# A change to a kernel

A Trainium2 kernel in Tile. Each change is traced through the code before it is run; then its result is given, and at the end why.

## The inputs

From the reference program:

~~~python
kernel_name = 'mk_flamingo_gated_d1_seqx_r8_ee8ec2'
~~~

The reference program's inputs, by name, type and shape:

~~~text
x: float32 [32, 128, 128]
ctx_1024: float32 [32, 128, 128]
g_xattn: float32 [1]
g_ffn: float32 [1]
L0_xattn_Wqkv: float32 [128, 384]
L0_xattn_bqkv: float32 [384]
L0_xattn_Wqkv_aux: float32 [128, 384]
L0_xattn_bqkv_aux: float32 [384]
L0_xattn_Wo: float32 [128, 128]
L0_xattn_bo: float32 [128]
L0_xattn_g: float32 [16]
L0_ffn_gate_w: float32 [64, 128]
L0_ffn_gate_bias: float32 [64]
L0_ffn_We_gate: float32 [64, 128, 64]
L0_ffn_We_up: float32 [64, 128, 64]
L0_ffn_We_down: float32 [64, 64, 128]
L0_ffn_Ws_gate: float32 [128, 64]
L0_ffn_Ws_up: float32 [128, 64]
L0_ffn_Ws_down: float32 [64, 128]
~~~

## The kernel

This version passes the check below.

~~~python
import math
from contextlib import ExitStack
import concourse.bass as bass
import concourse.tile as tile
from concourse import mybir
from concourse.bass import ts
from concourse.masks import make_identity
from concourse._compat import with_exitstack
F32 = mybir.dt.float32
AF = mybir.ActivationFunctionType
ALU = mybir.AluOpType
AX = mybir.AxisListType
PSUM = bass.MemoryType.PSUM
P = 128
H = 16
DH = 8
SLOT = 32
MX = 2 * DH
BG = 4
E = 64
F = 64
NPAIR = E // 2
PQ = 4
NG, TG, TOPK = 8, 4, 8
ROUTE_SCALE = 2.5
BIG = 3.0e38
EPS = 1e-5
@with_exitstack
def gated_block_kernel(
    ctx: ExitStack,
    tc: tile.TileContext,
    x: bass.AP,
    ctx_1024: bass.AP,
    g_xattn: bass.AP,
    g_ffn: bass.AP,
    Wqkv: bass.AP,
    bqkv: bass.AP,
    Wqkv_aux: bass.AP,
    bqkv_aux: bass.AP,
    Wo: bass.AP,
    bo: bass.AP,
    g_head: bass.AP,
    gate_w: bass.AP,
    gate_bias: bass.AP,
    We_gate: bass.AP,
    We_up: bass.AP,
    We_down: bass.AP,
    Ws_gate: bass.AP,
    Ws_up: bass.AP,
    Ws_down: bass.AP,
    out: bass.AP,
):
    nc = tc.nc
    B, S, D = x.shape
    NBLK = B // BG
    TB = BG * S
    const = ctx.enter_context(tc.tile_pool(name="const", bufs=1))
    keep = ctx.enter_context(tc.tile_pool(name="keep", bufs=1))
    dram = ctx.enter_context(tc.tile_pool(name="dram", bufs=1, space=bass.MemoryType.DRAM))
    ictx = ExitStack()
    init = ictx.enter_context(tc.tile_pool(name="init", bufs=1))
    x_sb = []
    for bg in range(NBLK):
        t = keep.tile([P, BG, D], F32, tag=f"x{bg}", name=f"x{bg}")
        x_sb.append(t)
        nc.sync.dma_start(out=t, in_=x[bg * BG : (bg + 1) * BG].rearrange("b t d -> t b d"))
    wqkv_sb = const.tile([P, 3 * D], F32, name="wqkv_sb")
    nc.scalar.dma_start(out=wqkv_sb, in_=Wqkv)
    wqkva_sb = const.tile([P, 3 * D], F32, name="wqkva_sb")
    nc.scalar.dma_start(out=wqkva_sb, in_=Wqkv_aux)
    wo_sb = const.tile([P, D], F32, name="wo_sb")
    for r in range(2):
        for g in range(4):
            p0, h0 = r * 64 + g * MX, g * SLOT + r * MX
            nc.scalar.dma_start(out=wo_sb[p0 : p0 + MX, :], in_=Wo[h0 : h0 + MX, :])
    gw_sb = init.tile([E, D], F32, name="gw_sb")
    nc.scalar.dma_start(out=gw_sb, in_=gate_w)
    brow = init.tile([1, 2, 3 * D], F32, name="brow")
    nc.scalar.dma_start(out=brow[:, 0, :], in_=bqkv.unsqueeze(0))
    nc.scalar.dma_start(out=brow[:, 1, :], in_=bqkv_aux.unsqueeze(0))
    def load_rows(src, n, name, pool=const):
        t = pool.tile([P, n], F32, name=name)
        nc.scalar.dma_start(out=t, in_=src.partition_broadcast(P))
        return t
    gx = load_rows(g_xattn, 1, "gx", init)
    gf = load_rows(g_ffn, 1, "gf", init)
    gh = load_rows(g_head, H, "gh", init)
    bv_bc = load_rows(bqkv[2 * D : 3 * D], D, "bv_bc", init)
    bva_bc = load_rows(bqkv_aux[2 * D : 3 * D], D, "bva_bc", init)
    bo_bc = load_rows(bo, D, "bo_bc", init)
    gb_bc = load_rows(gate_bias, E, "gb_bc")
    wg_sb = keep.tile([P, E, F], F32, name="wg_sb")
    wu_sb = keep.tile([P, E, F], F32, name="wu_sb")
    wd_sb = keep.tile([P, NPAIR, D], F32, name="wd_sb")
    wsg_sb = keep.tile([P, F], F32, name="wsg_sb")
    wsu_sb = keep.tile([P, F], F32, name="wsu_sb")
    wsd_sb = keep.tile([F, D], F32, name="wsd_sb")
    def load_expert_weights(step):
        e0, e1 = step * E // NBLK, (step + 1) * E // NBLK
        p0, p1 = e0 // 2, e1 // 2
        nc.gpsimd.dma_start(out=wg_sb[:, e0:e1, :], in_=We_gate[e0:e1].rearrange("e d f -> d e f"))
        nc.gpsimd.dma_start(out=wu_sb[:, e0:e1, :], in_=We_up[e0:e1].rearrange("e d f -> d e f"))
        nc.gpsimd.dma_start(
            out=wd_sb[:, p0:p1, :],
            in_=We_down[e0:e1].rearrange("(p e) f d -> (e f) p d", e=2),
        )
        if step == 0:
            nc.gpsimd.dma_start(out=wsg_sb, in_=Ws_gate)
            nc.gpsimd.dma_start(out=wsu_sb, in_=Ws_up)
            nc.gpsimd.dma_start(out=wsd_sb, in_=Ws_down)
    ident = const.tile([P, P], F32, name="ident")
    make_identity(nc, ident)
    one = init.tile([1, 1], F32, name="one")
    nc.gpsimd.memset(one, 1.0)
    eps_t = const.tile([P, 1], F32, name="eps_t")
    nc.gpsimd.memset(eps_t, EPS)
    mhalf = const.tile([P, BG], F32, name="mhalf")
    nc.gpsimd.memset(mhalf, -0.5)
    lower = const.tile([P, NG, NG], F32, name="lower")
    nc.gpsimd.memset(lower, 1.0)
    nc.gpsimd.affine_select(
        out=lower,
        in_=lower,
        compare_op=ALU.is_gt,
        fill=0.0,
        base=0,
        pattern=[[1, NG], [-1, NG]],
        channel_multiplier=0,
    )
    tgx = const.tile([P, 1], F32, name="tgx")
    nc.scalar.activation(tgx, gx, AF.Tanh)
    tgf = const.tile([P, 1], F32, name="tgf")
    nc.scalar.activation(tgf, gf, AF.Tanh)
    gcoef = init.tile([P, 2, H], F32, name="gcoef")
    nc.scalar.activation(gcoef[:, 1, :], gh, AF.Sigmoid)
    nc.vector.tensor_scalar(gcoef[:, 0, :], gcoef[:, 1, :], -1.0, 1.0, ALU.mult, ALU.add)
    wv_sb = const.tile([P, 2, D], F32, name="wv_sb")
    for kind, w in enumerate((wqkv_sb, wqkva_sb)):
        nc.vector.tensor_tensor(
            wv_sb[:, kind].rearrange("p (h e) -> p h e", e=DH),
            w[:, 2 * D : 3 * D].rearrange("p (h e) -> p h e", e=DH),
            gcoef[:, kind, :].unsqueeze(2).to_broadcast([P, H, DH]),
            ALU.mult,
        )
    nc.vector.tensor_scalar(wo_sb, wo_sb, tgx, None, ALU.mult)
    cv = init.tile([P, 2, 2, 4, MX], F32, name="cv")
    for kind, bias in enumerate((bv_bc, bva_bc)):
        for r in range(2):
            nc.vector.tensor_tensor(
                cv[:, kind, r].rearrange("p g (j e) -> p g j e", e=DH),
                bias.rearrange("p (g r j e) -> p r g j e", r=2, j=2, e=DH)[:, r],
                gcoef[:, kind, :]
                .rearrange("p (g r j) -> p r g j", r=2, j=2)[:, r]
                .unsqueeze(3)
                .to_broadcast([P, 4, 2, DH]),
                ALU.mult,
            )
    cvs = init.tile([P, D], F32, name="cvs")
    nc.vector.tensor_tensor(
        cvs,
        cv[:, 0].rearrange("p r g e -> p (r g e)"),
        cv[:, 1].rearrange("p r g e -> p (r g e)"),
        ALU.add,
    )
    wpad = const.tile([P, 3, 2, 4, SLOT], F32, name="wpad")
    nc.gpsimd.memset(wpad, 0.0)
    bpad = init.tile([1, 3, 2, 4, SLOT], F32, name="bpad")
    nc.gpsimd.memset(bpad, 0.0)
    nc.gpsimd.memset(bpad[:, 1:3, :, :, MX : MX + 1], 1.0)
    for n, (w, br, off) in enumerate(((wqkv_sb, 0, 0), (wqkv_sb, 0, D), (wqkva_sb, 1, D))):
        nc.vector.tensor_copy(
            wpad[:, n, :, :, 0:MX],
            w[:, off : off + D].rearrange("p (g r e) -> p r g e", r=2, e=MX),
        )
        nc.vector.tensor_copy(
            bpad[:, n, :, :, 0:MX],
            brow[:, br, off : off + D].rearrange("p (g r e) -> p r g e", r=2, e=MX),
        )
    blk = init.tile([P, H, DH], F32, name="blk")
    nc.gpsimd.memset(blk, 1.0)
    for base, step, mult in ((0, -DH, 1), (DH - 1, DH, -1)):
        nc.gpsimd.affine_select(
            out=blk,
            in_=blk,
            compare_op=ALU.is_ge,
            fill=0.0,
            base=base,
            pattern=[[step, H], [0, DH]],
            channel_multiplier=mult,
        )
    mask = const.tile([P, 4], F32, name="mask")
    nc.vector.tensor_reduce(
        mask, blk[:, :, 0].rearrange("p (g j) -> p j g", j=4), AX.X, ALU.add
    )
    bcol = const.tile([P, 3, 2], F32, name="bcol")
    gwT = const.tile([P, E], F32, name="gwT")
    tgbo = const.tile([P, D], F32, name="tgbo")
    with tc.tile_pool(name="ps_init", bufs=1, space=PSUM) as psi:
        bps = psi.tile([P, 6], F32, name="bps")
        for n in range(3):
            for r in range(2):
                nc.tensor.matmul(
                    bps[:, n * 2 + r : n * 2 + r + 1],
                    bpad[:, n, r].rearrange("p g e -> p (g e)"),
                    one,
                    start=True,
                    stop=True,
                )
        nc.vector.tensor_copy(bcol.rearrange("p n r -> p (n r)"), bps)
        gps = psi.tile([P, E], F32, name="gps")
        nc.tensor.transpose(gps, gw_sb, ident[:E, :E])
        nc.vector.tensor_copy(gwT, gps)
        cps = psi.tile([P, D], F32, name="cps")
        nc.tensor.transpose(cps, cvs, ident)
        cvT = init.tile([P, D], F32, name="cvT")
        nc.vector.tensor_copy(cvT, cps)
        bops = psi.tile([P, D], F32, name="bops")
        nc.tensor.matmul(bops, cvT, wo_sb, start=True, stop=True)
        nc.vector.scalar_tensor_tensor(tgbo, bo_bc, tgx, bops, ALU.mult, ALU.add)
    ictx.close()
    def ln_stats(pool, src, mv):
        st = pool.tile([P, nc.vector.BN_STATS_DIM], F32, tag="bnst", name="bnst", bufs=4)
        nc.vector.bn_stats(st, src)
        nc.vector.bn_aggr(mv, st)
    def ln_rstd(mv, rstd):
        nc.scalar.activation(rstd, mv[:, :, 1], AF.Sqrt, bias=eps_t)
        nc.vector.reciprocal(rstd, rstd)
    mv2 = [keep.tile([P, BG, 2], F32, tag=f"mv2_{i}", name=f"mv2_{i}") for i in range(NBLK)]
    rs2 = [keep.tile([P, BG], F32, tag=f"rs2_{i}", name=f"rs2_{i}") for i in range(NBLK)]
    with ExitStack() as actx:
        fix = actx.enter_context(tc.tile_pool(name="fix", bufs=1))
        lp = actx.enter_context(tc.tile_pool(name="lp", bufs=2))
        work = actx.enter_context(tc.tile_pool(name="work", bufs=2))
        ps_s = actx.enter_context(tc.tile_pool(name="ps_s", bufs=3, space=PSUM))
        ps_m = actx.enter_context(tc.tile_pool(name="ps_m", bufs=2, space=PSUM))
        vpads = [
            [fix.tile([P, BG, 4, 4, SLOT], F32, tag=f"v{n}_{kind}", name=f"v{n}_{kind}") for kind in range(2)]
            for n in range(2)
        ]
        for pair in vpads:
            for t in pair:
                nc.gpsimd.memset(t, 0.0)
                tv = t.rearrange("p i g (r j) e -> p (i g r) j e", j=2)
                for j in range(2):
                    nc.gpsimd.memset(tv[:, :, j, MX + j : MX + j + 1], 1.0)
        nmpads = [fix.tile([P, 4, 4, SLOT], F32, tag=f"nm{n}", name=f"nm{n}") for n in range(3)]
        for t in nmpads:
            nc.gpsimd.memset(t, 0.0)
        def bank(name):
            return ps_m.tile([P, 512], F32, tag="m", name=name)
        def banks(name):
            return ps_s.tile([P, 2, 512], F32, tag="s", name=name)
        groups = {}
        halves = {}
        def prepare(bg):
            ctx_sb = lp.tile([P, BG, D], F32, tag="ctx", name=f"ctx{bg}")
            nc.sync.dma_start(
                out=ctx_sb, in_=ctx_1024[bg * BG : (bg + 1) * BG].rearrange("b t d -> t b d")
            )
            load_expert_weights(bg)
            mv = lp.tile([P, BG, 2], F32, tag="mv", name=f"mv{bg}")
            rs = lp.tile([P, BG], F32, tag="rs", name=f"rs{bg}")
            for i in range(BG):
                ln_stats(work, x_sb[bg][:, i, :], mv[:, i, :])
                if i == 1:
                    yield
            nc.gpsimd.tensor_scalar(rs, mv[:, :, 1], EPS, None, ALU.add)
            nc.gpsimd.tensor_tensor(rs, rs, mhalf, ALU.pow)
            xn = lp.tile([P, BG, D], F32, tag="xn", name=f"xn{bg}", bufs=1)
            for i in range(BG):
                nc.gpsimd.tensor_scalar(
                    xn[:, i, :],
                    x_sb[bg][:, i, :],
                    mv[:, i, 0:1],
                    rs[:, i : i + 1],
                    ALU.subtract,
                    ALU.mult,
                )
            yield
            tp = banks(f"tp{bg}")
            for n, src in enumerate((xn, ctx_sb)):
                for i in range(BG):
                    nc.tensor.transpose(tp[:, n, ts(i, P)], src[:, i, :], ident)
            srcT = lp.tile([P, 2, TB], F32, tag="srcT", name=f"srcT{bg}", bufs=1)
            nc.scalar.copy(srcT, tp)
            nc.gpsimd.tensor_tensor(
                x_sb[bg], x_sb[bg], tgbo.unsqueeze(1).to_broadcast([P, BG, D]), ALU.add
            )
            yield
            qkk = [
                lp.tile([P, 2, TB], F32, tag=f"qk{n}", name=f"qk{bg}_{n}") for n in range(3)
            ]
            for n, kind in enumerate((0, 0, 1)):
                pp = banks(f"pp{bg}_{n}")
                for r in range(2):
                    nc.tensor.matmul(
                        pp[:, r],
                        wpad[:, n, r].rearrange("p g e -> p (g e)"),
                        srcT[:, kind],
                        start=True,
                        stop=True,
                    )
                    nc.scalar.activation(
                        qkk[n][:, r], pp[:, r], AF.Identity, bias=bcol[:, n, r : r + 1]
                    )
                yield
            vs = vpads[bg % 2]
            vp = banks(f"vp{bg}")
            for kind in range(2):
                for i in range(BG):
                    nc.tensor.matmul(
                        vp[:, kind, ts(i, D)],
                        srcT[:, kind, ts(i, P)],
                        wv_sb[:, kind],
                        start=True,
                        stop=True,
                    )
                v4 = vp[:, kind].rearrange("p (ig r j e) -> p ig r j e", r=2, j=2, e=DH)
                o4 = vs[kind].rearrange("p i g (r j) e -> p (i g) r j e", j=2)
                for j in range(2):
                    nc.scalar.copy(
                        o4[:, :, :, j, j * DH : (j + 1) * DH], v4[:, :, :, j, :]
                    )
                yield
            groups[bg] = (qkk[0], (qkk[1], qkk[2]), vs)
            for h in range(2):
                t = [lp.tile([P, 2, 2, 2 * S], F32, tag=f"bd{n}", name=f"bd{bg}_{h}_{n}") for n in range(3)]
                for n in (1, 0, 2):
                    for j in range(2):
                        nc.gpsimd.tensor_scalar(
                            t[n][:, :, j, :],
                            qkk[n][:, :, ts(h, 2 * S)],
                            mask[:, j : j + 1],
                            None,
                            ALU.mult,
                        )
                    if h == 0 or n == 2:
                        yield
                halves[2 * bg + h] = t
        def unit_parts(u):
            b, kind = divmod(u, 2)
            bg, i = divmod(b, BG)
            q, ks, vs = groups[bg]
            bd = halves[b // 2]
            return b, kind, i, q, ks[kind], vs[kind], bd[0], bd[1 + kind]
        nm_of = {}
        def scores_max(u, gp):
            b, kind, i, q, k, v, qbd, kbd = unit_parts(u)
            nm = nmpads[u % 3]
            sp = ps_s.tile([P, 2, 4, S], F32, tag="s", name=f"sp{u}_{gp}")
            for r in range(2):
                for gg in range(2):
                    p0 = (2 * gp + gg) * SLOT
                    nc.tensor.matmul(
                        sp[:, gg, 2 * r : 2 * r + 2, :],
                        q[p0 : p0 + MX, r, ts(i, S)],
                        kbd[p0 : p0 + MX, r, :, ts(i % 2, S)],
                        start=True,
                        stop=True,
                    )
            nc.vector.tensor_reduce(
                nm[:, :, 2 * gp : 2 * gp + 2, MX].rearrange("p b g -> p g b"),
                sp,
                AX.X,
                ALU.max,
                negate=True,
            )
            nm_of[u] = nm
        qa_of = {}
        def queries(u):
            b, kind, i, q, k, v, qbd, kbd = unit_parts(u)
            nm = nm_of.pop(u)
            nt = bank(f"nt{u}")
            for n in range(4):
                nc.tensor.transpose(
                    nt[:, ts(n, S)], nm[:, n].rearrange("p g e -> p (g e)"), ident
                )
            qa = work.tile([P, 2, 2, S], F32, tag="qa", name=f"qa{u}")
            nc.vector.tensor_tensor(
                qa,
                nt.rearrange("p (r j s) -> p r j s", r=2, j=2),
                qbd[:, :, :, ts(i % 2, S)],
                ALU.add,
            )
            qa_of[u] = qa
        p_of = {}
        def softmax(u):
            b, kind, i, q, k, v, qbd, kbd = unit_parts(u)
            qa = qa_of.pop(u)
            pt = work.tile([P, 4, 4, S], F32, tag="pt", name=f"pt{u}")
            for gp in range(2):
                sp = ps_s.tile([P, 2, 4, S], F32, tag="s", name=f"st{u}_{gp}")
                for r in range(2):
                    for gg in range(2):
                        p0 = (2 * gp + gg) * SLOT
                        nc.tensor.matmul(
                            sp[:, gg, 2 * r : 2 * r + 2, :],
                            k[p0 : p0 + MX + 1, r, ts(i, S)],
                            qa[p0 : p0 + MX + 1, r],
                            start=True,
                            stop=True,
                        )
                nc.scalar.activation(
                    pt[:, 2 * gp : 2 * gp + 2], sp, AF.Exp, scale=1.0 / math.sqrt(DH)
                )
            p_of[u] = pt
        op_of = {}
        def values(u):
            b, kind, i, q, k, v, qbd, kbd = unit_parts(u)
            pt = p_of.pop(u)
            if kind == 0:
                op_of[b] = bank(f"op{b}")
            op = op_of[b].rearrange("p (k r s) -> p k r s", k=2, r=2)
            for r in range(2):
                for j in range(2):
                    for g in range(4):
                        nc.tensor.matmul(
                            op[g * SLOT : (g + 1) * SLOT, kind, r],
                            v[:, i, g, 2 * r + j, :],
                            pt[:, g, 2 * r + j, :],
                            start=j == 0,
                            stop=j == 1,
                        )
            if kind == 0:
                return
            osb = work.tile([P, 4, S], F32, tag="osb", name=f"osb{b}")
            nc.scalar.copy(osb.rearrange("p n s -> p (n s)"), op_of.pop(b))
            return osb
        def divide(b, osb):
            ot = bank(f"ot{b}")
            for n in range(4):
                nc.tensor.transpose(ot[:, ts(n, S)], osb[:, n, :], ident)
            oh = ot.rearrange("p (n e) -> p n e", e=SLOT)
            rd = work.tile([P, H, 2], F32, tag="rd", name=f"rd{b}")
            nc.vector.reciprocal(rd, oh[:, :, MX : MX + 2])
            at = work.tile([P, H, 2, DH], F32, tag="at", name=f"at{b}")
            nc.vector.tensor_tensor(
                at,
                oh[:, :, 0:MX].rearrange("p n (j e) -> p n j e", e=DH),
                rd.unsqueeze(3).to_broadcast([P, H, 2, DH]),
                ALU.mult,
            )
            mix = work.tile([P, D], F32, tag="mix", name=f"mix{b}")
            af = at.rearrange("p n j e -> p (n j e)")
            nc.gpsimd.tensor_tensor(mix, af[:, 0:D], af[:, D : 2 * D], ALU.add)
            return mix
        def project(b, mix):
            bg, i = divmod(b, BG)
            mt = bank(f"mt{b}")
            nc.tensor.transpose(mt[:, 0:S], mix, ident)
            msb = work.tile([P, S], F32, tag="msb", name=f"msb{b}")
            nc.scalar.copy(msb, mt[:, 0:S])
            yp = bank(f"yp{b}")
            nc.tensor.matmul(yp[:, 0:D], msb, wo_sb, start=True, stop=True)
            nc.vector.tensor_tensor(
                x_sb[bg][:, i, :], yp[:, 0:D], x_sb[bg][:, i, :], ALU.add
            )
            ln_stats(work, x_sb[bg][:, i, :], mv2[bg][:, i, :])
        for _ in prepare(0):
            pass
        NU = 2 * B
        steps = iter(())
        got, mixed = None, None
        for u in range(NU + 4):
            if u % (2 * BG) == 0 and u // (2 * BG) + 1 < NBLK:
                for _ in steps:
                    pass
                steps = prepare(u // (2 * BG) + 1)
            if u < NU:
                scores_max(u, 0)
            if 0 <= u - 1 < NU:
                queries(u - 1)
            if u < NU:
                scores_max(u, 1)
            if mixed is not None:
                project(*mixed)
                mixed = None
            if got is not None:
                mixed = (got[0], divide(*got))
                got = None
            next(steps, None)
            if 0 <= u - 1 < NU:
                softmax(u - 1)
            next(steps, None)
            if 0 <= u - 2 < NU:
                osb = values(u - 2)
                if osb is not None:
                    got = ((u - 2) // 2, osb)
            if u % (2 * BG) == 2 * BG - 1:
                for _ in steps:
                    pass
        assert got is None
        if mixed is not None:
            project(*mixed)
    with ExitStack() as mctx:
        fix = mctx.enter_context(tc.tile_pool(name="mfix", bufs=1))
        rt = mctx.enter_context(tc.tile_pool(name="rt", bufs=2))
        cwp = mctx.enter_context(tc.tile_pool(name="cwp", bufs=3))
        hp = mctx.enter_context(tc.tile_pool(name="hp", bufs=3))
        ps_g = mctx.enter_context(tc.tile_pool(name="ps_g", bufs=2, space=PSUM))
        ps_u = mctx.enter_context(tc.tile_pool(name="ps_u", bufs=3, space=PSUM))
        ps_y = mctx.enter_context(tc.tile_pool(name="ps_y", bufs=1, space=PSUM))
        ps_m = mctx.enter_context(tc.tile_pool(name="ps_m2", bufs=2, space=PSUM))
        def bank(name):
            return ps_m.tile([P, 512], F32, tag="m", name=name)
        for t in range(NBLK):
            ln_rstd(mv2[t], rs2[t])
        xT, scores = [], []
        for t in range(NBLK):
            xn = rt.tile([P, BG, D], F32, tag="xn2", name=f"xn2_{t}")
            for i in range(BG):
                nc.vector.tensor_scalar(
                    xn[:, i, :],
                    x_sb[t][:, i, :],
                    mv2[t][:, i, 0:1],
                    rs2[t][:, i : i + 1],
                    ALU.subtract,
                    ALU.mult,
                )
            tp = bank(f"xtp{t}")
            for i in range(BG):
                nc.tensor.transpose(tp[:, ts(i, P)], xn[:, i, :], ident)
            xt = fix.tile([P, TB], F32, tag=f"xT{t}", name=f"xT{t}")
            nc.vector.tensor_copy(xt, tp)
            lg = bank(f"lg{t}")
            for i in range(BG):
                nc.tensor.matmul(lg[:, ts(i, E)], xt[:, ts(i, P)], gwT, start=True, stop=True)
            sc = fix.tile([P, BG, E], F32, tag=f"sc{t}", name=f"sc{t}")
            nc.scalar.activation(sc.rearrange("p t e -> p (t e)"), lg[:, 0 : BG * E], AF.Sigmoid)
            xT.append(xt)
            scores.append(sc)
        w_dram = [
            dram.tile([E, TB], F32, tag=f"wd{t}", name=f"w_dram{t}") for t in range(NBLK)
        ]
        V = nc.vector
        def route(t):
            def new(shape, tag):
                return rt.tile([P, *shape], F32, tag=tag, name=f"{tag}_{t}")
            s = scores[t]
            sb = new([BG, E], "sb")
            V.tensor_tensor(sb, s, gb_bc.unsqueeze(1).to_broadcast([P, BG, E]), ALU.add)
            v = sb.rearrange("p t (g m) -> p (t g) m", g=NG)
            G = BG * NG
            hi, lo = new([G, 4], "hi4"), new([G, 4], "lo4")
            V.tensor_tensor(hi, v[:, :, 0:4], v[:, :, 4:8], ALU.max)
            V.tensor_tensor(lo, v[:, :, 0:4], v[:, :, 4:8], ALU.min)
            yield
            for m in (2, 1):
                h2, l2, mn = new([G, m], f"hi{m}"), new([G, m], f"lo{m}"), new([G, m], f"mn{m}")
                V.tensor_tensor(mn, hi[:, :, 0:m], hi[:, :, m : 2 * m], ALU.min)
                V.tensor_tensor(l2, lo[:, :, 0:m], lo[:, :, m : 2 * m], ALU.max)
                V.tensor_tensor(h2, hi[:, :, 0:m], hi[:, :, m : 2 * m], ALU.max)
                V.tensor_tensor(l2, l2, mn, ALU.max)
                hi, lo = h2, l2
                yield
            gs = new([BG, NG], "gs")
            V.tensor_tensor(
                gs.rearrange("p t g -> p (t g)"), hi[:, :, 0], lo[:, :, 0], ALU.add
            )
            other = gs.unsqueeze(2).to_broadcast([P, BG, NG, NG])
            own = gs.unsqueeze(3).to_broadcast([P, BG, NG, NG])
            gt, eq = new([BG, NG, NG], "gt"), new([BG, NG, NG], "eq")
            V.tensor_tensor(gt, other, own, ALU.is_gt)
            V.tensor_tensor(eq, other, own, ALU.is_equal)
            yield
            V.tensor_tensor(
                eq, eq, lower.unsqueeze(1).to_broadcast([P, BG, NG, NG]), ALU.mult
            )
            V.tensor_tensor(gt, gt, eq, ALU.add)
            yield
            gm = new([G], "gm")
            V.tensor_reduce(gm, gt.rearrange("p t i j -> p (t i) j"), AX.X, ALU.add)
            V.tensor_scalar(gm, gm, float(TG), None, ALU.is_lt)
            pen = new([G], "pen")
            V.tensor_scalar(pen, gm, BIG, -BIG, ALU.mult, ALU.add)
            yield
            mk = new([BG, E], "mk")
            mkg = mk.rearrange("p t (g m) -> p (t g) m", g=NG)
            V.tensor_tensor(mkg, v, gm.unsqueeze(2).to_broadcast([P, G, E // NG]), ALU.mult)
            V.tensor_tensor(mkg, mkg, pen.unsqueeze(2).to_broadcast([P, G, E // NG]), ALU.add)
            yield
            rp = new([BG, E], "rp")
            for i in range(BG):
                top = rt.tile([P, TOPK], F32, tag="top", name=f"top{t}_{i}", bufs=4)
                V.max(top, mk[:, i, :])
                V.match_replace(rp[:, i, :], top, mk[:, i, :], -3.3e38)
                if i % 2:
                    yield
            tw = new([BG, E], "tw")
            V.tensor_tensor(tw, rp, mk, ALU.not_equal)
            V.tensor_tensor(tw, tw, s, ALU.mult)
            yield
            den = new([BG], "den")
            V.tensor_reduce(den, tw, AX.X, ALU.add)
            V.tensor_scalar(den, den, 1e-20, None, ALU.add)
            V.reciprocal(den, den)
            V.tensor_tensor(tw, tw, den.unsqueeze(2).to_broadcast([P, BG, E]), ALU.mult)
            V.tensor_scalar(tw, tw, ROUTE_SCALE, None, ALU.mult)
            yield
            wp = bank(f"wp{t}")
            for i in range(BG):
                nc.tensor.transpose(wp[0:E, ts(i, P)], tw[:, i, :], ident)
            wT = rt.tile([E, TB], F32, tag="wT", name=f"wT{t}")
            nc.scalar.copy(wT, wp[0:E, :])
            nc.sync.dma_start(out=w_dram[t], in_=wT)
        def load_weights(t, n):
            cw = cwp.tile([P, PQ, TB], F32, tag="cw", name=f"cw{t}_{n}")
            rows = w_dram[t].rearrange("(n p e) t -> n e p t", p=PQ, e=2)
            for e in range(2):
                nc.sync.dma_start(
                    out=cw[e * F : (e + 1) * F], in_=rows[n, e].partition_broadcast(F)
                )
            return cw
        def down(t, yp, n, h):
            nc.tensor.matmul(
                yp,
                wd_sb[:, n, :] if n < NPAIR else wsd_sb,
                h if n < NPAIR else h[0:F],
                start=n == 0,
                stop=n == NPAIR,
            )
        def finish(t, yp):
            ysb = hp.tile([P, TB], F32, tag="ysb", name=f"ysb{t}", bufs=2)
            nc.scalar.activation(ysb, yp, AF.Identity, scale=tgf)
            yt = bank(f"yt{t}")
            for i in range(BG):
                nc.tensor.transpose(yt[:, ts(i, P)], ysb[:, ts(i, P)], ident)
            osb = hp.tile([P, BG, D], F32, tag="osb2", name=f"osb2_{t}", bufs=2)
            nc.vector.tensor_tensor(
                osb.rearrange("p t d -> p (t d)"),
                yt,
                x_sb[t].rearrange("p t d -> p (t d)"),
                ALU.add,
            )
            nc.sync.dma_start(
                out=out[t * BG : (t + 1) * BG].rearrange("b t d -> t b d"), in_=osb
            )
        for _ in route(0):
            pass
        LAG = 2
        waiting = []
        cws = {}
        for t in range(NBLK):
            yp = ps_y.tile([P, TB], F32, tag="y", name=f"y{t}")
            steps = route(t + 1) if t + 1 < NBLK else iter(())
            for n in range(NPAIR + 1):
                m = P if n < NPAIR else F
                if n < NPAIR and n % PQ == 0:
                    cws[n // PQ] = load_weights(t, n // PQ)
                gp = ps_g.tile([P, TB], F32, tag="g", name=f"g{t}_{n}")
                up = ps_u.tile([P, TB], F32, tag="u", name=f"u{t}_{n}")
                for dst, wr, ws in ((gp, wg_sb, wsg_sb), (up, wu_sb, wsu_sb)):
                    lhsT = (
                        wr[:, 2 * n : 2 * n + 2, :].rearrange("p e f -> p (e f)")
                        if n < NPAIR
                        else ws
                    )
                    nc.tensor.matmul(dst[0:m], lhsT, xT[t], start=True, stop=True)
                sg = hp.tile([P, TB], F32, tag="sg", name=f"sg{t}_{n}")
                nc.scalar.activation(sg[0:m], gp[0:m], AF.Silu)
                if n < NPAIR:
                    sw = hp.tile([P, TB], F32, tag="sw", name=f"sw{t}_{n}")
                    nc.gpsimd.tensor_tensor(sw, sg, cws[n // PQ][:, n % PQ, :], ALU.mult)
                else:
                    sw = sg
                h = hp.tile([P, TB], F32, tag="h", name=f"h{t}_{n}")
                nc.vector.tensor_tensor(h[0:m], up[0:m], sw[0:m], ALU.mult)
                waiting.append((t, yp, n, h))
                if len(waiting) > LAG:
                    done = waiting.pop(0)
                    down(*done)
                    if done[2] == NPAIR:
                        finish(done[0], done[1])
                next(steps, None)
            for _ in steps:
                pass
        for done in waiting:
            down(*done)
        finish(done[0], done[1])
_INS = [
    "x",
    "ctx_1024",
    "g_xattn",
    "g_ffn",
    "L0_xattn_Wqkv",
    "L0_xattn_bqkv",
    "L0_xattn_Wqkv_aux",
    "L0_xattn_bqkv_aux",
    "L0_xattn_Wo",
    "L0_xattn_bo",
    "L0_xattn_g",
    "L0_ffn_gate_w",
    "L0_ffn_gate_bias",
    "L0_ffn_We_gate",
    "L0_ffn_We_up",
    "L0_ffn_We_down",
    "L0_ffn_Ws_gate",
    "L0_ffn_Ws_up",
    "L0_ffn_Ws_down",
]
_OUTS = [((32, 128, 128), "float32")]
def kernel(**inputs):
    import numpy as _np
    import concourse.bacc as _bacc
    import concourse.tile as _tile
    from concourse import mybir as _mybir
    from concourse.bass_utils import run_bass_kernel_spmd as _run
    nc = _bacc.Bacc("TRN2", target_bir_lowering=False, num_devices=1)
    arrays, args = {}, []
    for name in _INS:
        a = _np.ascontiguousarray(inputs[name])
        arrays[f"in_{name}_dram"] = a
        args.append(
            nc.dram_tensor(
                f"in_{name}_dram", a.shape, _mybir.dt.from_np(a.dtype), kind="ExternalInput"
            ).ap()
        )
    for i, (shape, dtype) in enumerate(_OUTS):
        dt = _mybir.dt.from_np(_np.dtype(dtype))
        args.append(nc.dram_tensor(f"out_{i}_dram", shape, dt, kind="ExternalOutput").ap())
    with _tile.TileContext(nc) as tc:
        gated_block_kernel(tc, *args)
    r = _run(nc, [arrays], core_ids=[0])
    got = tuple(r.results[0][f"out_{i}_dram"] for i in range(len(_OUTS)))
    return got[0]
~~~

## The check

Each version is built for the chip and then run in the instruction-level simulator with its race detector on. The run must end, and the outputs must be finite and agree with the reference within bounds. A version can fail by a data race, a semaphore race, a deadlock, NaN or inf, wrong values, a read of memory that it has not written, or a refusal by the build. The simulator fills memory that was never written with NaN and refuses most reads of bytes that still belong to an earlier tile. Tile gives a tile its slot at its first write; tiles of one tag take their slots in the order in which the code first writes them, while other ready work may be reordered; a deadlock over slots is found when the kernel is built.

## Change 1, to the kernel above

~~~diff
--- before.py
+++ after.py
@@ -277,45 +277,63 @@
                     ALU.mult,
                 )
             yield
-            tp = banks(f"tp{bg}")
+            srcT = lp.tile([P, 2, TB], F32, tag="srcT", name=f"srcT{bg}", bufs=1)
             for n, src in enumerate((xn, ctx_sb)):
+                tp = bank(f"tp{bg}_{n}")
                 for i in range(BG):
-                    nc.tensor.transpose(tp[:, n, ts(i, P)], src[:, i, :], ident)
-            srcT = lp.tile([P, 2, TB], F32, tag="srcT", name=f"srcT{bg}", bufs=1)
-            nc.scalar.copy(srcT, tp)
-            nc.gpsimd.tensor_tensor(
-                x_sb[bg], x_sb[bg], tgbo.unsqueeze(1).to_broadcast([P, BG, D]), ALU.add
-            )
-            yield
+                    nc.tensor.transpose(tp[:, ts(i, P)], src[:, i, :], ident)
+                nc.scalar.copy(srcT[:, n], tp)
+                if n == 0:
+                    nc.gpsimd.tensor_tensor(
+                        x_sb[bg], x_sb[bg], tgbo.unsqueeze(1).to_broadcast([P, BG, D]), ALU.add
+                    )
+                yield
             qkk = [
                 lp.tile([P, 2, TB], F32, tag=f"qk{n}", name=f"qk{bg}_{n}") for n in range(3)
             ]
+            bds = [
+                [
+                    lp.tile([P, 2, 2, 2 * S], F32, tag=f"bd{n}", name=f"bd{bg}_{h}_{n}")
+                    for n in range(3)
+                ]
+                for h in range(2)
+            ]
+            def block_diagonal(h, n, r):
+                for j in range(2):
+                    nc.gpsimd.tensor_scalar(
+                        bds[h][n][:, r, j, :],
+                        qkk[n][:, r, ts(h, 2 * S)],
+                        mask[:, j : j + 1],
+                        None,
+                        ALU.mult,
+                    )
             for n, kind in enumerate((0, 0, 1)):
-                pp = banks(f"pp{bg}_{n}")
                 for r in range(2):
+                    pp = bank(f"pp{bg}_{n}_{r}")
                     nc.tensor.matmul(
-                        pp[:, r],
+                        pp,
                         wpad[:, n, r].rearrange("p g e -> p (g e)"),
                         srcT[:, kind],
                         start=True,
                         stop=True,
                     )
                     nc.scalar.activation(
-                        qkk[n][:, r], pp[:, r], AF.Identity, bias=bcol[:, n, r : r + 1]
-                    )
-                yield
+                        qkk[n][:, r], pp, AF.Identity, bias=bcol[:, n, r : r + 1]
+                    )
+                    block_diagonal(0, n, r)
+                    yield
             vs = vpads[bg % 2]
-            vp = banks(f"vp{bg}")
             for kind in range(2):
+                vp = bank(f"vp{bg}_{kind}")
                 for i in range(BG):
                     nc.tensor.matmul(
-                        vp[:, kind, ts(i, D)],
+                        vp[:, ts(i, D)],
                         srcT[:, kind, ts(i, P)],
                         wv_sb[:, kind],
                         start=True,
                         stop=True,
                     )
-                v4 = vp[:, kind].rearrange("p (ig r j e) -> p ig r j e", r=2, j=2, e=DH)
+                v4 = vp.rearrange("p (ig r j e) -> p ig r j e", r=2, j=2, e=DH)
                 o4 = vs[kind].rearrange("p i g (r j) e -> p (i g) r j e", j=2)
                 for j in range(2):
                     nc.scalar.copy(
@@ -323,20 +341,12 @@
                     )
                 yield
             groups[bg] = (qkk[0], (qkk[1], qkk[2]), vs)
-            for h in range(2):
-                t = [lp.tile([P, 2, 2, 2 * S], F32, tag=f"bd{n}", name=f"bd{bg}_{h}_{n}") for n in range(3)]
-                for n in (1, 0, 2):
-                    for j in range(2):
-                        nc.gpsimd.tensor_scalar(
-                            t[n][:, :, j, :],
-                            qkk[n][:, :, ts(h, 2 * S)],
-                            mask[:, j : j + 1],
-                            None,
-                            ALU.mult,
-                        )
-                    if h == 0 or n == 2:
-                        yield
-                halves[2 * bg + h] = t
+            halves[2 * bg] = bds[0]
+            halves[2 * bg + 1] = bds[1]
+            for n in range(3):
+                for r in range(2):
+                    block_diagonal(1, n, r)
+                yield
         def unit_parts(u):
             b, kind = divmod(u, 2)
             bg, i = divmod(b, BG)
@@ -344,27 +354,27 @@
             bd = halves[b // 2]
             return b, kind, i, q, ks[kind], vs[kind], bd[0], bd[1 + kind]
         nm_of = {}
-        def scores_max(u, gp):
+        def scores_max(u):
             b, kind, i, q, k, v, qbd, kbd = unit_parts(u)
             nm = nmpads[u % 3]
-            sp = ps_s.tile([P, 2, 4, S], F32, tag="s", name=f"sp{u}_{gp}")
             for r in range(2):
-                for gg in range(2):
-                    p0 = (2 * gp + gg) * SLOT
+                sp = banks(f"sp{u}_{r}").rearrange("p a (b s) -> p (a b) s", s=2 * S)
+                for g in range(4):
+                    p0 = g * SLOT
                     nc.tensor.matmul(
-                        sp[:, gg, 2 * r : 2 * r + 2, :],
+                        sp[:, g],
                         q[p0 : p0 + MX, r, ts(i, S)],
                         kbd[p0 : p0 + MX, r, :, ts(i % 2, S)],
                         start=True,
                         stop=True,
                     )
-            nc.vector.tensor_reduce(
-                nm[:, :, 2 * gp : 2 * gp + 2, MX].rearrange("p b g -> p g b"),
-                sp,
-                AX.X,
-                ALU.max,
-                negate=True,
-            )
+                nc.vector.tensor_reduce(
+                    nm[:, 2 * r : 2 * r + 2, :, MX].rearrange("p j g -> p g j"),
+                    sp.rearrange("p g (j s) -> p g j s", j=2),
+                    AX.X,
+                    ALU.max,
+                    negate=True,
+                )
             nm_of[u] = nm
         qa_of = {}
         def queries(u):
@@ -387,45 +397,44 @@
         def softmax(u):
             b, kind, i, q, k, v, qbd, kbd = unit_parts(u)
             qa = qa_of.pop(u)
-            pt = work.tile([P, 4, 4, S], F32, tag="pt", name=f"pt{u}")
-            for gp in range(2):
-                sp = ps_s.tile([P, 2, 4, S], F32, tag="s", name=f"st{u}_{gp}")
-                for r in range(2):
-                    for gg in range(2):
-                        p0 = (2 * gp + gg) * SLOT
-                        nc.tensor.matmul(
-                            sp[:, gg, 2 * r : 2 * r + 2, :],
-                            k[p0 : p0 + MX + 1, r, ts(i, S)],
-                            qa[p0 : p0 + MX + 1, r],
-                            start=True,
-                            stop=True,
-                        )
+            pt = work.tile([P, 2, 4, 2, S], F32, tag="pt", name=f"pt{u}")
+            for r in range(2):
+                st = banks(f"st{u}_{r}").rearrange("p a (b s) -> p (a b) s", s=2 * S)
+                for g in range(4):
+                    p0 = g * SLOT
+                    nc.tensor.matmul(
+                        st[:, g],
+                        k[p0 : p0 + MX + 1, r, ts(i, S)],
+                        qa[p0 : p0 + MX + 1, r],
+                        start=True,
+                        stop=True,
+                    )
                 nc.scalar.activation(
-                    pt[:, 2 * gp : 2 * gp + 2], sp, AF.Exp, scale=1.0 / math.sqrt(DH)
+                    pt[:, r].rearrange("p g j s -> p g (j s)"),
+                    st,
+                    AF.Exp,
+                    scale=1.0 / math.sqrt(DH),
                 )
             p_of[u] = pt
-        op_of = {}
+        osb_of = {}
         def values(u):
             b, kind, i, q, k, v, qbd, kbd = unit_parts(u)
             pt = p_of.pop(u)
-            if kind == 0:
-                op_of[b] = bank(f"op{b}")
-            op = op_of[b].rearrange("p (k r s) -> p k r s", k=2, r=2)
+            op = bank(f"op{u}").rearrange("p (n s) -> p n s", s=S)
             for r in range(2):
                 for j in range(2):
                     for g in range(4):
                         nc.tensor.matmul(
-                            op[g * SLOT : (g + 1) * SLOT, kind, r],
+                            op[g * SLOT : (g + 1) * SLOT, r],
                             v[:, i, g, 2 * r + j, :],
-                            pt[:, g, 2 * r + j, :],
+                            pt[:, r, g, j, :],
                             start=j == 0,
                             stop=j == 1,
                         )
             if kind == 0:
-                return
-            osb = work.tile([P, 4, S], F32, tag="osb", name=f"osb{b}")
-            nc.scalar.copy(osb.rearrange("p n s -> p (n s)"), op_of.pop(b))
-            return osb
+                osb_of[b] = work.tile([P, 4, S], F32, tag="osb", name=f"osb{b}")
+            nc.scalar.copy(osb_of[b][:, 2 * kind : 2 * kind + 2, :], op[:, 0:2])
+            return osb_of.pop(b) if kind else None
         def divide(b, osb):
             ot = bank(f"ot{b}")
             for n in range(4):
@@ -463,15 +472,11 @@
         got, mixed = None, None
         for u in range(NU + 4):
             if u % (2 * BG) == 0 and u // (2 * BG) + 1 < NBLK:
-                for _ in steps:
-                    pass
                 steps = prepare(u // (2 * BG) + 1)
-            if u < NU:
-                scores_max(u, 0)
             if 0 <= u - 1 < NU:
                 queries(u - 1)
             if u < NU:
-                scores_max(u, 1)
+                scores_max(u)
             if mixed is not None:
                 project(*mixed)
                 mixed = None
~~~

### Trace

1. The hunks, in order.
 - `tp`: one two-bank tile of tag "s" becomes two one-bank tiles of tag "m". `srcT` is filled half by half, and the `tgbo` add moves after half 0.
 - `bds`: six block-diagonal tiles are named early, and `block_diagonal(h, n, r)` writes one r at a time.
 - `pp` and `vp`: one-bank tiles of tag "m", with more yields for `pp`.
 - The old `for h in range(2)` block is replaced by `block_diagonal(1, n, r)`.
 - `scores_max(u)`: the gp split becomes an r split, four g per two-bank tile of tag "s".
 - `softmax`: the same split, and `pt` becomes [P,2,4,2,S].
 - `values`: `op` per unit in tag "m", `osb` filled in two copies.
 - Loop: one drain is removed, and `queries` comes before both halves of `scores_max`.

2. `tp`. `tp[:, ts(i, P)]` for i=0..3 covers columns 0..511, all 2 KiB of one bank. `nc.scalar.copy(srcT[:, n], tp)` reads the same 512. `xn` fills half 0 and `ctx_sb` half 1, and `srcT[:, kind]` is read only later, after both. The gpsimd add on `x_sb[bg]` writes bytes that `xn` was computed from. That is a write after reads of one tile, which Tile tracks. Nothing is lost here.

3. Do the segments finish in time? Yields are 1 (stats), 1 (xn), 2 (tp), 6 (pp), 2 (vp), 3 (h=1), so 15 yields and 16 segments. Two `next` calls per unit over 8 units give 16, and at `u % 8 == 7` the remainder is drained. The removed drain at `u % 8 == 0` had nothing left to run. `groups[1]` and `halves[2]`, `halves[3]` exist before `scores_max(8)`.

4. Slots of `bd0..2` (two each). bg 0 holds both. bg 1's first `bd0` write is in segment 5, at u=2. The old half 0 is read last by `queries(3)`, at u=4, so the write stands earlier in the code than that read. Can a cycle form? `block_diagonal` is gpsimd work that reads `qkk` and `mask` and holds no PSUM tile. `queries(3)` needs `nt`, `nm` and old `qbd`, and none of these depends on bg 1's `bd`. The write waits while other ready work goes on, and the release follows. The old h=1 writes at u=5 stood before `queries(7)` at u=8 in the same manner. Each half is complete by `scores_max(8)` and `scores_max(12)`. No cycle is shown.

5. `qk{n}`, two slots. bg 2's first write is at u=10, and bg 0's last reader is `softmax(7)` at u=8. `vpads[0]` is rewritten at u=13, after `values(7)` at u=9. `xn` and `srcT` with one buffer: bg 2 writes from u=8 and u=9 on, after bg 1's last reads by u=5. All are ordered.

6. Tag "m", two banks. Each of `tp`, `pp`, `vp`, `nt`, `op`, `ot`, `mt`, `yp` is written by TensorE and evacuated by an ACT or DVE instruction issued next to it. `op` is no longer held over two units. In `project`, `mt` is read by the copy to `msb` before `yp` is used. No holder waits on a later holder. PSUM remains 3·2 + 2 = 8 banks.

7. `values`. `op[g*32:(g+1)*32, r]`, with r=0,1, fills columns 0..255 on all 128 partitions, and `op[:, 0:2]` reads just that. The start/stop pair for one (g, r) straddles j with other g between them. Those others lie in different quadrants, so by the Trainium skill's "PSUM" page their bit clearing does not reach this one. r=1 starts only after r=0 is complete. These matmuls have K=128, so every one is full in rows. `osb[:, 0:2]` comes from kind 0 and `osb[:, 2:4]` from kind 1, complete before `divide`.

8. Indices of `scores_max` and `softmax`. `sp.rearrange("p a (b s) -> p (a b) s", s=2 * S)` has s=256 and b=2, so index g is columns 256g..256g+255 of 1024. The maximum goes to `nm[:, 2r+j, g, MX]`, as the transposes by `nm[:, n]` expect. `pt[:, r, g, j, :]` in `values` agrees with the exp's `pt[:, r]`, order g then (j s). The rhs stays [16,2,128] against a 256-wide output: element counts are equal, and the printed lines do not show whether the builder insists on equal rank. The values are right if the writes land.

9. The banks in `scores_max`. A bank is 512 fp32. g=0 writes columns 0..255 and g=1 writes 256..511, both in the first bank; g=2 and g=3 share the second. The operands are `q[p0 : p0 + MX, ...]` with p0 = 0, 32, 64, 96 and K=16. Each g therefore starts in its own row group, with M=128, so each matmul writes all four quadrants of its bank.

10. The old layout for comparison: `sp[:, gg, 2 * r : 2 * r + 2, :]` with [P,2,4,S] gave each gg a bank of 4·128 = 512. For gp=0, bank 0 saw only p0=0 and bank 1 only p0=32. Both r into one bank came from one row tile. In the new code, for u=0 and r=0, the stream is row tile 0 → bank A, row tile 32 → bank A, row tile 64 → bank B, row tile 96 → bank B, with adjacent instructions and N=256.

11. Does something order the pair g=0, g=1? Both run on TensorE, are independent, and touch disjoint columns. Between them there is only queue order and no wait. The Trainium skill's "TensorE: Matmul & The Clock Gate" says that matmuls in distinct row groups run concurrently, starting about 4 ns apart. The "PSUM" page says that two TensorE writes from different row tiles of one tiling mode into one bank × quadrant raise the collision error at four or more fp32 columns. Disjoint columns do not help. Tile gives two TensorE instructions queue order only, which does not suffice across row tiles. The suspicion stays open: no line closes it.

12. `softmax` repeats the pattern: `k[p0 : p0 + MX + 1, ...]` has K=17, still one 32-row strip, and `st[:, g]` pairs p0=0 with 32 and 64 with 96 in one bank. Every unit has four such pairs per pass; a middle unit (u=30) and the last (u=63) are the same. `pp`, `vp`, `tp` and the projections use all rows and do not collide.

13. Weighing: slots, yields, indices and tile lifetimes hold. The bank sharing by row tiles 0/32 and 64/96 begins with the first `scores_max(0)` and is there on every schedule that keeps adjacent matmuls together. A rank refusal in step 8 is only a possibility. The forecast is a PSUM bank conflict between unordered TensorE writes, first met in `scores_max(0)`.

Verdict before the run: it fails with a data race (chance of passing: 8 in 100).

### Result

The version failed with a data race.

~~~text
PsumBankConflict: PSUM bank conflict (core 0): PE WRITE(sp0_0_356) and the earlier PE WRITE(sp0_0_356) both use PSUM bank 0, partitions 0-31, and nothing orders them: the earlier instruction is PE instruction #32 and engine PE is only synchronized with PE instructions through #23. PSUM collision: two Tensor Engine matmuls from different row tiles (stationary operands at SBUF partitions 0 and 32, tiling mode 32x128) write the same PSUM bank quadrant (partitions 0-127 and 0-127) without ordering. The PE array runs different row tiles of one tiling mode concurrently; on trn2 this is NRT error 1004 (PSUM_COLLISION) at 4 or more fp32 columns per matmul and silently wrong sums at 1-2 columns.
Prior Instruction I-357 :  PE Matmult wait:S[Pool_49]>=47 out=[dt.float32@sp0_0_356_set:[[1024, 128], [1, 256]]] in=[dt.float32@bd0_0_1_295_set:[[1024, 16], [256, 2], [1, 128]], dt.float32@qk0_0_291_set:[[1024, 16], [1, 128]]] start_tensor_calc=True stop_tensor_calc=True tile_size=(32, 128) tile_position=(0, 0) 
Current Instruction I-358 :  PE Matmult out=[dt.float32@sp0_0_356_set+256:[[1024, 128], [1, 256]]] in=[dt.float32@bd0_0_1_295_set+32768:[[1024, 16], [256, 2], [1, 128]], dt.float32@qk0_0_291_set+32768:[[1024, 16], [1, 128]]] start_tensor_calc=True stop_tensor_calc=True tile_size=(32, 128) tile_position=(32, 0) 
~~~

## Trying a fix

Steps 9 to 11 found it: `sp0_0_356` at offset 0 from row tile 0 (I-357) and at +256 from row tile 32 (I-358) share bank 0, unordered. A repair must give each g its own bank; `softmax`, named in step 12, needs the same.

~~~diff
--- before.py
+++ after.py
@@ -358,18 +358,19 @@
             b, kind, i, q, k, v, qbd, kbd = unit_parts(u)
             nm = nmpads[u % 3]
-            for r in range(2):
-                sp = banks(f"sp{u}_{r}").rearrange("p a (b s) -> p (a b) s", s=2 * S)
-                for g in range(4):
-                    p0 = g * SLOT
-                    nc.tensor.matmul(
-                        sp[:, g],
-                        q[p0 : p0 + MX, r, ts(i, S)],
-                        kbd[p0 : p0 + MX, r, :, ts(i % 2, S)],
-                        start=True,
-                        stop=True,
-                    )
+            for gp in range(2):
+                sp = banks(f"sp{u}_{gp}").rearrange("p a (b s) -> p a b s", s=S)
+                for r in range(2):
+                    for gg in range(2):
+                        p0 = (2 * gp + gg) * SLOT
+                        nc.tensor.matmul(
+                            sp[:, gg, 2 * r : 2 * r + 2, :],
+                            q[p0 : p0 + MX, r, ts(i, S)],
+                            kbd[p0 : p0 + MX, r, :, ts(i % 2, S)],
+                            start=True,
+                            stop=True,
+                        )
                 nc.vector.tensor_reduce(
-                    nm[:, 2 * r : 2 * r + 2, :, MX].rearrange("p j g -> p g j"),
-                    sp.rearrange("p g (j s) -> p g j s", j=2),
+                    nm[:, :, 2 * gp : 2 * gp + 2, MX].rearrange("p b g -> p g b"),
+                    sp,
                     AX.X,
                     ALU.max,
@@ -399,18 +400,19 @@
             qa = qa_of.pop(u)
             pt = work.tile([P, 2, 4, 2, S], F32, tag="pt", name=f"pt{u}")
-            for r in range(2):
-                st = banks(f"st{u}_{r}").rearrange("p a (b s) -> p (a b) s", s=2 * S)
-                for g in range(4):
-                    p0 = g * SLOT
-                    nc.tensor.matmul(
-                        st[:, g],
-                        k[p0 : p0 + MX + 1, r, ts(i, S)],
-                        qa[p0 : p0 + MX + 1, r],
-                        start=True,
-                        stop=True,
-                    )
+            for gp in range(2):
+                st = banks(f"st{u}_{gp}").rearrange("p a (b s) -> p a b s", s=S)
+                for r in range(2):
+                    for gg in range(2):
+                        p0 = (2 * gp + gg) * SLOT
+                        nc.tensor.matmul(
+                            st[:, gg, 2 * r : 2 * r + 2, :],
+                            k[p0 : p0 + MX + 1, r, ts(i, S)],
+                            qa[p0 : p0 + MX + 1, r],
+                            start=True,
+                            stop=True,
+                        )
                 nc.scalar.activation(
-                    pt[:, r].rearrange("p g j s -> p g (j s)"),
-                    st,
+                    pt[:, :, 2 * gp : 2 * gp + 2].rearrange("p r g j s -> p g r (j s)"),
+                    st.rearrange("p g (r j) s -> p g r (j s)", r=2),
                     AF.Exp,
                     scale=1.0 / math.sqrt(DH),
~~~

Each bank of an `sp` or `st` tile now receives both r from a single row tile, and a reused slot waits for its reader, so the conflict should close in both functions. PSUM stays at 6 + 2 banks. The new risk is the strided exp output into `pt`, which has partitions plus three free dimensions and keeps the order that `values` reads. An ordering fault hidden behind the first remains possible, but steps 3 to 6 speak against one. Chance of passing: 88 in 100.

The patched version passed the check.

The run confirms that both functions pass under the check with each g in its own bank and that the strided exp output into `pt` is accepted; the patched version was not run on a chip. The patch cures the fault and gives up the r split of the `sp` and `st` tiles. "A repair must give each g its own bank" is too strong: an ordering wait would also serve. The `softmax` hunk was not tested alone.

## Why change 1 failed

The Trainium skill's "PSUM" page gives the rule: TensorE writes from different row tiles of one tiling mode into one bank and quadrant need an order that the queue does not give. Before the change, `sp[:, gg, 2 * r : 2 * r + 2, :]` gave each gg a whole bank, written from one row tile. On a chip, the page reports error 1004 for such writes at four or more fp32 columns.

The trace in hindsight. The forecast was right. Step 11 decided it, resting on the layout in step 9. Step 10 names what protected the first kernel. These three steps hold.

The failing run settles step 8's doubt: the build accepted the 256-wide output against the [2, 128] moving operand. Step 4 closed on "No cycle is shown"; both versions were built, so no slot deadlock was found, and the patched version kept those lines and passed. Step 12's second place, `softmax`, was not reported by the failing run, and the patched version no longer has that pairing.

To carry over. When a change regroups small-K matmuls within PSUM tiles, list for each bank the start partitions of the operands that write it. Writes from two different row tiles of one tiling mode into one bank and quadrant need an ordering beyond the TensorE queue, even at disjoint columns.
